# A change to a kernel

A Trainium2 kernel in raw Bass. Each change is traced through the code before it is run; then its result is given, and at the end why.

## The inputs

From the reference program:

~~~python
kernel_name = 'mk_decoder_preln_d2_seqx_r4_fde7f2'
~~~

The reference program's inputs, by name, type and shape:

~~~text
x: float32 [32, 256, 256]
ctx_768: float32 [32, 256, 192]
L0_attn_w_q: float32 [16, 16]
L0_attn_b_q: float32 [16, 16]
L0_attn_w_k: float32 [16, 16]
L0_attn_b_k: float32 [16, 16]
L0_attn_v_w: float32 [256, 256]
L0_attn_out_w: float32 [256, 256]
L0_xattn_Wq: float32 [256, 256]
L0_xattn_bq: float32 [256]
L0_xattn_Wk: float32 [192, 256]
L0_xattn_bk: float32 [256]
L0_xattn_Wv: float32 [192, 256]
L0_xattn_bv: float32 [256]
L0_xattn_Wo: float32 [256, 256]
L0_xattn_bo: float32 [256]
L0_ffn_Wg: float32 [256, 16]
L0_ffn_bg: float32 [16]
L0_ffn_W1: float32 [16, 256, 1024]
L0_ffn_b1: float32 [16, 1024]
L0_ffn_W2: float32 [16, 1024, 256]
L0_ffn_b2: float32 [16, 256]
L1_attn_Wq: float32 [256, 256]
L1_attn_Wk: float32 [256, 256]
L1_xattn_Wq: float32 [256, 256]
L1_xattn_Wk: float32 [192, 256]
L1_xattn_Wv: float32 [192, 256]
L1_xattn_Wo: float32 [256, 256]
L1_ffn_w_gate: float32 [704, 256]
L1_ffn_w_up: float32 [704, 256]
L1_ffn_w_down: float32 [256, 704]
~~~

## The kernel

This version passes the check below. Parts that the changes do not touch are left out, as marked.

~~~python
from contextlib import ExitStack
import math
import numpy as np
import concourse.bass as bass
import concourse.mybir as mybir
F32 = mybir.dt.float32
BF16 = mybir.dt.bfloat16
F16 = mybir.dt.float16
I32 = mybir.dt.int32
ALU = mybir.AluOpType
ACT = mybir.ActivationFunctionType
AX = mybir.AxisListType
P = 128
B = 32
S = 256
D = 256
DC = 192
H = 16
DH = D // H
TC = S // P
KC = D // P
E = 16
FH = 1024
CAP = B * S // E
FI = 704
BLK = 16
EPS = 1e-5
CLAMP = 10000.0
LUT = 1024
LUT_PER_RAD = LUT / (2.0 * math.pi)
SCALE = DH ** -0.5
# ... lines 32 to 34 left out
STACK3 = len(SLOTS3) * DH
STACK2 = len(SLOTS2) * 2 * DH
ATTEND = H + 4
class Box:
    pass
class Queue:
    def __init__(self, engine, before):
        self.engine, self.before, self.seen = engine, before, {}
    def wait_ge(self, sem, value):
        if value > self.seen.get(sem.name, 0):
            self.engine.wait_ge(sem, self.before.get(sem.name, 0) + value)
            self.seen[sem.name] = value
class Core:
    def __init__(self, nc, ctx):
        self.nc, self.ctx, self.memory = nc, ctx, ctx
        self.before, self.raised = {}, {}
# ... lines 51 to 53 left out
        self.banks = [ctx.enter_context(nc.psum_tensor(f"bank{i}", [P, 512], F32)) for i in range(8)]
        self.idle = ctx.enter_context(nc.semaphore("idle"))
        self.pool_made, self.dve_made, self.pe_made = (self.sem(f"made_by_{n}") for n in ("pool", "dve", "pe"))
# ... lines 57 to 61 left out
        self.bank_out = [(self.idle, 0)] * 8
        self.p_out = [(self.idle, 0)] * 8
    def sb(self, name, shape, dt=F32):
        return self.memory.enter_context(self.nc.sbuf_tensor(name, shape, dt))
    def ring(self, name, n, shape, dt=F32):
        return [self.sb(f"{name}{i}", shape, dt) for i in range(n)]
    def new_sem(self, name):
        return self.ctx.enter_context(self.nc.semaphore(name))
    def sem(self, name, raises=None):
        sem = self.idle_sems.pop() if self.idle_sems else self.new_sem(name)
        self.before[sem.name] = self.raised.get(sem.name, 0)
        for queue in (self.pe, self.dve, self.act, self.pool, self.sp):
            queue.seen.pop(sem.name, None)
        if raises is not None:
            self.raised[sem.name] = self.before[sem.name] + raises
            self.phase_sems.append(sem)
        return sem
    def step(self, sem, instruction):
        self.steps[sem.name] += 1
        instruction.then_inc(sem, 1)
    def all_of(self, sem):
        return sem, self.steps[sem.name]
    def pair(self, name, raises=None):
        return [self.sem(f"{name}{i}", raises) for i in range(2)]
def halves(t):
# ... lines 87 to 96 stand in the diff
def load(c, out, rows, **how):
    c.nc.sync.dma_start(out, rows, **how).then_inc(c.loaded, 16)
    c.loads += 1
def load_weights(c, name, ap, cols, dt=F32):
    rows = ap.shape[0]
    t = c.sb(name, [P, -(-rows // P), cols], dt)
    full = rows // P
# ... lines 104 to 110 stand in the diff
    load(c, t[:, :], ap)
    return t
def setup_constants(c):
    nc = c.nc
    k = c.consts = Box()
    k.ident, k.ident_bf = c.sb("ident", [P, P]), c.sb("ident_bf", [P, P], BF16)
    k.causal, k.ones = c.sb("causal", [P, P]), c.sb("ones", [P, P])
    k.mhalf = c.sb("mhalf", [P, 8])
# ... lines 119 to 148 stand in the diff
        pool.wait_ge(*c.all_of(c.pool_made))
# ... lines 150 to 155 stand in the diff
    x.v = c.ring("xa_v", 2, [P, TC, H, WIDE])
    s = x.s = Box()
# ... lines 158 to 166 left out
    s.split, s.rows_turned, s.rows = c.sem("xa_split"), c.sem("xa_rowT"), c.sem("xa_row")
# ... lines 168 to 190 left out
    x.rows = c.ring(f"xa{layer}_row", 2, [6 * H, S], BF16)
    x.raw, x.rec = c.sb(f"xa{layer}_raw", [P, 2, 2, S]), c.sb(f"xa{layer}_rec", [P, 2, TC, H // 2])
    x.o, x.o_t = c.sb(f"xa{layer}_o", [P, TC, D]), c.sb(f"xa{layer}_ot", [P, KC, S])
def dve_xa_stats(c, x, ready, value, b):
# ... lines 195 to 205 left out
    dve.tensor_scalar(c.xa.var[:, :], c.xa.mv[:, :, 1], EPS, None, ALU.add).then_inc(s.ln, 1)
def pool_xa_power(c, b):
    s = c.xa.s
    c.pool.wait_ge(s.ln, 4 * b + 3)
    c.nc.gpsimd.tensor_tensor(c.xa.rstd[:, :], c.xa.var[:, :], c.consts.mhalf[:, 0:TC], ALU.pow).then_inc(s.pow, 1)
# ... lines 211 to 231 left out
    c.bank_out[bank] = (s.xn_t, b + 1)
# ... lines 233 to 238 left out
    s, par = c.xa.s, b % 2
# ... lines 240 to 255 left out
    c.bank_out[bank] = (s.rest_q, b + 1)
# ... lines 257 to 261 left out
    c.bank_out[bank] = (s.rest_k, b + 1)
# ... lines 263 to 269 left out
def side_rest(c, bank, out, high, column):
# ... lines 271 to 273 left out
    for m in range(KC):
        last = c.nc.vector.scalar_tensor_tensor(out=out[:, m, :], in0=ps[:, m, :], scalar=column[:, m:m + 1],
# ... lines 276 to 316 left out
    s, par = c.xa.s, b % 2
# ... lines 318 to 322 left out
    s, par = c.xa.s, b % 2
# ... lines 324 to 339 left out
    c.bank_out[bank] = (s.v, b + 1)
def act_xa_values(c, bank, b):
    s, par = c.xa.s, b % 2
# ... lines 343 to 347 left out
    s, par, bank = c.xa.s, b % 2, 2 + n % 2
# ... lines 349 to 356 left out
    c.bank_out[bank] = (s.max_taken, 16 * b + n + 1)
# ... lines 358 to 370 left out
def act_xa_floor(c, b):
# ... lines 372 to 374 left out
    c.nc.scalar.activation(x.bound[:, 1], x.bound[:, 0], ACT.Exp, bias=c.consts.minus_clamp[:, 0:1],
                           scale=-SCALE).then_inc(s.floor, 1)
def pool_xa_split(c, src, kinds, b):
    s, x, pool = c.xa.s, c.xa, c.nc.gpsimd
    first, middle, last = (x.bound_parts[:, :, 0:kinds, n, :].rearrange("p c a h -> p a c h") for n in range(3))
# ... lines 380 to 403 left out
    c.bank_out[bank] = (s.rows, b + 1)
def act_xa_rows(c, bank, kinds, b):
    s, par = c.xa.s, b % 2
# ... lines 407 to 412 left out
    s, par = c.xa.s, b % 2
# ... lines 414 to 416 left out
    s, par, bank = c.xa.s, b % 2, 2 + n // 2 % 2
# ... lines 418 to 424 left out
    c.bank_out[bank] = (s.clipped, 8 * b + n // 2 + 1)
def pe_xa_score(c, b, n):
    s, par, bank = c.xa.s, b % 2, n % 2
# ... lines 428 to 434 left out
    c.bank_out[bank] = (s.exp, 16 * b + n + 1)
def act_xa_exp(c, b, n):
# ... lines 437 to 439 left out
    c.nc.scalar.activation(c.xa.p_beside[:, n // 2 % 4, :, n % 2, :], halves(c.banks[n % 2]), ACT.Exp,
                           scale=SCALE).then_inc(s.exp, 1)
# ... lines 442 to 476 left out
def act_xa_raw(c, b, half):
# ... lines 478 to 480 left out
    c.nc.scalar.activation(c.xa.raw[:, half], halves(c.banks[4 + half]), ACT.Copy).then_inc(s.raw, 1)
# ... lines 482 to 486 left out
    c.bank_out[bank] = (s.normed, 4 * b + 2 * half + 2)
def dve_xa_normalise(c, b, half):
# ... lines 489 to 491 left out
    c.nc.vector.reciprocal(x.rec[:, half], ps[:, :, :, DH]).then_inc(s.normed, 1)
    c.dve.wait_ge(s.normed, 4 * b + 2 * half + 1)
    c.dve.wait_ge(s.o_turned, b)
    c.nc.vector.tensor_tensor(x.o.rearrange("p c (h d) -> p c h d", d=DH)[:, :, heads, :], ps[:, :, :, 0:DH],
                              x.rec[:, half].unsqueeze(3).broadcast_to([P, TC, H // 2, DH]), ALU.mult).then_inc(s.normed, 1)
# ... lines 497 to 501 left out
    c.bank_out[bank] = (s.o_t, b + 1)
def act_xa_out_t(c, b):
# ... lines 504 to 506 left out
    c.nc.scalar.activation(c.xa.o_t[:, :, :], halves(c.banks[4]), ACT.Copy).then_inc(s.o_t, 1)
def pe_xa_project(c, bank, w, b):
# ... lines 509 to 511 left out
    token_matmuls(c, bank, c.xa.o_t, w.Wo).then_inc(s.projected, 1)
    c.bank_out[bank] = (s.added, b - B + 1)
def dve_xa_add(c, bank, residual, out, b):
    s = c.xa.s
    c.dve.wait_ge(s.projected, b + 1)
    c.nc.vector.tensor_tensor(out[:, :, :], halves(c.banks[bank]), residual[:, :, :], ALU.add).then_inc(s.added, 1)
def setup_rotary(c):
# ... lines 519 to 526 left out
    r.q_stack, r.k_stack = ([t.bitcast(F16)[0:STACK2, :].rearrange("p (h s) -> p h s", h=H) for t in ring]
                            for ring in (c.w1, c.w2))
# ... lines 529 to 531 left out
    s = r.s = Box()
# ... lines 533 to 535 left out
    s.index, s.wrapped, s.sine = c.sem("ra_idx", B), c.sem("ra_mod", B), c.sem("ra_sin", 3 * B)
    s.high, s.low = c.sem("ra_high", B), c.sem("ra_low", 4 * B)
    s.q_in, s.k_in = c.pair("ra_qs_in", 96 * B // 2), c.pair("ra_ks_in", 96 * B // 2)
    s.scored, s.exp, s.masked = c.sem("ra_score", 16 * B), c.sem("ra_exp", 16 * B), c.sem("ra_mask", 16 * B)
    s.summed, s.raw, s.raw_turned = c.sem("ra_pv", 4 * B), c.sem("ra_raw", 2 * B), c.sem("ra_rawT", 2 * B)
# ... lines 541 to 584 stand in the diff
    c.nc.sync.dma_start(c.ra.x[b % 4][:, :, :], rows).then_inc(s.x_in[b % 4], 16)
def dve_ra_stats(c, b):
    s, r, dve = c.ra.s, c.ra, c.nc.vector
    c.dve.wait_ge(s.x_in[b % 4], 16 * (b // 4 + 1))
    for k in range(TC):
        m = dve.bn_stats(r.stats[:, k, :], r.x[b % 4][:, k, :])
    m.then_inc(s.ln, 1)
    c.dve.wait_ge(s.ln, 4 * b + 1)
    for k in range(TC):
        m = dve.bn_aggr(r.mv[:, k, :], r.stats[:, k, :])
    m.then_inc(s.ln, 1)
    c.dve.wait_ge(s.ln, 4 * b + 2)
    dve.tensor_scalar(r.var[:, :], r.mv[:, :, 1], EPS, None, ALU.add).then_inc(s.ln, 1)
def pool_ra_power(c, b):
    s, r = c.ra.s, c.ra
    c.pool.wait_ge(s.ln, 4 * b + 3)
    c.nc.gpsimd.tensor_tensor(r.rstd[:, :], r.var[:, :], c.consts.mhalf[:, 0:TC], ALU.pow).then_inc(s.pow, 1)
def dve_ra_normed(c, b):
    s, r = c.ra.s, c.ra
    c.dve.wait_ge(s.pow, b + 1)
    c.dve.wait_ge(s.xn_turned, b)
    for k in range(TC):
        by_head = r.xn[:, k, :].rearrange("p (c d a) -> p a c d", c=KC, d=DH)
        m = c.nc.vector.tensor_scalar(by_head, r.x[b % 4][:, k, :].rearrange("p (a c d) -> p a c d", c=KC, d=DH),
                                      r.mv[:, k, 0:1], r.rstd[:, k:k + 1], ALU.subtract, ALU.mult)
    m.then_inc(s.ln, 1)
def pe_ra_turn(c, b):
    s, bank = c.ra.s, 7
    c.pe.wait_ge(s.ln, 4 * b + 4)
    c.pe.wait_ge(*c.bank_out[bank])
    turn(c, bank, c.ra.xn, [P, P]).then_inc(s.xn_turned, 1)
    c.bank_out[bank] = (s.index, b + 1)
def act_ra_xn_t(c, b):
    s = c.ra.s
    c.act.wait_ge(s.xn_turned, b + 1)
    c.act.wait_ge(s.v_made, b)
    c.nc.scalar.activation(c.ra.xn_t[:, :, :], halves(c.banks[7]), ACT.Copy).then_inc(s.xn_t, 1)
def pe_ra_values(c, b):
    s, bank = c.ra.s, 7
    c.pe.wait_ge(s.xn_t, b + 1)
    c.pe.wait_ge(*c.bank_out[bank])
    token_matmuls(c, bank, c.ra.xn_t, c.wa.Wv).then_inc(s.v_made, 1)
    c.bank_out[bank] = (s.v, b + 1)
def act_ra_values(c, b):
    s, par = c.ra.s, b % 2
# ... lines 630 to 632 left out
    c.nc.scalar.activation(c.ra.v[par][:, :, :, 0:DH], by_head, ACT.Copy).then_inc(s.v, 1)
def dve_ra_index(c, b):
    s, r, w, ps, dve = c.ra.s, c.ra, c.wa, halves(c.banks[7]), c.nc.vector
    c.dve.wait_ge(s.xn_t, b + 1)
    c.dve.wait_ge(s.low, 4 * b)
    for n, (scale, shift) in enumerate(((w.scale_q, w.shift_q), (w.scale_k, w.shift_k))):
        for k in range(KC):
            m = dve.tensor_scalar(r.index[:, n, k, :], ps[:, k, :], scale[:, k:k + 1], shift[:, k:k + 1], ALU.mult, ALU.add)
    m.then_inc(s.index, 1)
    c.dve.wait_ge(s.index, b + 1)
    whole = r.index.rearrange("p n c s -> p (n c s)")
    dve.tensor_scalar(whole, whole, LUT - 1, None, ALU.bitwise_and).then_inc(s.wrapped, 1)
def act_ra_sines(c, b):
    s, r, act = c.ra.s, c.ra, c.nc.scalar
    cosine, sine = (r.sine[:, a].rearrange("p n c s -> p (n c s)") for a in range(2))
    index = r.index.rearrange("p n c s -> p (n c s)")
    c.act.wait_ge(s.wrapped, b + 1)
    act.activation(cosine, index, ACT.Abs, bias=c.consts.minus_pi[:, 0:1], scale=2.0 * math.pi / LUT).then_inc(s.sine, 1)
    c.act.wait_ge(s.sine, 3 * b + 1)
    act.activation(cosine, cosine, ACT.Sin, bias=c.consts.quarter[:, 0:1], scale=-1.0).then_inc(s.sine, 1)
    act.activation(sine, index, ACT.Sin, bias=c.consts.minus_pi[:, 0:1], scale=2.0 * math.pi / LUT).then_inc(s.sine, 1)
def act_ra_high(c, b):
    s, r = c.ra.s, c.ra
    c.act.wait_ge(s.sine, 3 * b + 3)
    c.act.wait_ge(s.q_in[1 - b % 2], 96 * ((b + 1) // 2))
    c.act.wait_ge(s.k_in[1 - b % 2], 96 * ((b + 1) // 2))
    c.nc.scalar.activation(r.parts[:, :, 0].rearrange("p a n c s -> p a (n c s)"),
                           r.sine[:, :, :, :, :].rearrange("p a n c s -> p a (n c s)"), ACT.Copy).then_inc(s.high, 1)
def pool_ra_low(c, b, which):
    s, r = c.ra.s, c.ra
    c.pool.wait_ge(s.high, b + 1)
    for kind in range(2):
        c.nc.gpsimd.tensor_tensor(r.parts[:, kind, 1, which], r.sine[:, kind, which], r.parts[:, kind, 0, which],
                                  ALU.subtract).then_inc(s.low, 1)
def sp_ra_stack(c, b, which):
    s, r, par = c.ra.s, c.ra, b % 2
# ... lines 669 to 676 left out
    s, r, par, bank = c.ra.s, c.ra, b % 2, n % 2
# ... lines 678 to 685 left out
    c.bank_out[bank] = (s.exp, 16 * b + n + 1)
def act_ra_exp(c, b, n):
# ... lines 688 to 692 left out
    c.nc.scalar.activation(c.xa.p_after[:, n // 2 % 4, n % 2, 0:S + P], c.banks[n % 2][:, 0:S + P], ACT.Exp,
                           scale=1.0 / math.sqrt(2.0 * DH)).then_inc(s.exp, 1)
    c.p_out[n % 8] = (s.summed, 4 * b + n // 4 + 1)
def pool_ra_mask(c, b, n):
# ... lines 697 to 699 left out
    c.nc.gpsimd.affine_select(out=diagonal, in_=diagonal, compare_op=ALU.is_ge, fill=0.0, base=0,
                              pattern=[[0, TC], [1, P]], channel_multiplier=-1).then_inc(s.masked, 1)
# ... lines 702 to 720 left out
    c.bank_out[bank] = (s.normed, 4 * b + 2 * half + 2)
def dve_ra_normalise(c, b, half):
# ... lines 723 to 728 left out
    c.nc.vector.tensor_tensor(r.o.rearrange("p c (h d) -> p c h d", d=DH)[:, :, heads, :], ps[:, :, :, 0:DH],
                              r.rec[:, half].unsqueeze(3).broadcast_to([P, TC, H // 2, DH]), ALU.mult).then_inc(s.normed, 1)
# ... lines 731 to 735 left out
    c.bank_out[bank] = (s.o_t, b + 1)
def act_ra_out_t(c, b):
# ... lines 738 to 740 left out
    c.nc.scalar.activation(c.ra.o_t[:, :, :], halves(c.banks[4]), ACT.Copy).then_inc(s.o_t, 1)
def pe_ra_project(c, bank, b):
# ... lines 743 to 745 left out
    token_matmuls(c, bank, c.ra.o_t, c.wa.Wo).then_inc(s.projected, 1)
    c.bank_out[bank] = (s.added, b + 1)
def dve_ra_add(c, bank, b):
# ... lines 749 to 751 left out
    c.nc.vector.tensor_tensor(c.ra.x1[b % 4][:, :, :], halves(c.banks[bank]), c.ra.x[b % 4][:, :, :], ALU.add).then_inc(s.added, 1)
def pool_a_bias(c, b):
    s, x1 = c.ra.s, c.ra.x1[b % 4]
    c.pool.wait_ge(c.xa.s.ln, 4 * b + 4)
    c.pool.wait_ge(c.wx.biased, 1)
    c.nc.gpsimd.tensor_tensor(x1[:, :, :], x1[:, :, :], c.wx.bias[:, :].unsqueeze(1).broadcast_to([P, TC, D]),
                              ALU.add).then_inc(s.x1, 1)
def pe_a_project(c, bank, b):
# ... lines 760 to 762 left out
    token_matmuls(c, bank, c.xa.o_t, c.wx.Wo).then_inc(s.projected, 1)
    c.bank_out[bank] = (c.ra.s.ended, b + 1)
def dve_a_end(c, bank, b):
    s, r, par = c.ra.s, c.ra, b % 2
# ... lines 767 to 769 left out
    c.dve.wait_ge(c.rt.s.xn, b - 1)
    c.nc.vector.tensor_tensor(r.x2[par][:, :, :], halves(c.banks[bank]), r.x1[b % 4][:, :, :], ALU.add).then_inc(s.ended, 1)
def sp_a_end(c, rows, b):
    s, par = c.ra.s, b % 2
    c.sp.wait_ge(s.ended, b + 1)
    c.nc.sync.dma_start(rows, c.ra.x2[par][:, :, :]).then_inc(s.x2_out[par], 16)
# ... lines 776 to 779 left out
def setup_router(c, d):
# ... lines 781 to 785 left out
    r.wg, r.bg, r.countdown = c.sb("rt_wg", [P, KC, E]), c.sb("rt_bg", [P, TC, E]), c.sb("rt_down", [P, TC, E])
    r.diff, r.eq, r.hot, r.ex, r.pos = (c.sb("rt_" + n, [P, TC, E]) for n in ("diff", "eq", "hot", "ex", "pos"))
    r.mx, r.rank, r.place, r.sum, r.gate, r.base, r.over, r.at, r.keep = (
        c.sb("rt_" + n, [P, TC]) for n in ("mx", "rank", "place", "sum", "gate", "base", "over", "at", "keep"))
    r.before = c.ring("rt_before", 2, [P, TC, E])
    r.index = c.ring("rt_i", 3, [P, TC], I32)
    r.slots, r.gates = c.sb("rt_slots", [P, CHUNKS]), c.sb("rt_gates", [P, CHUNKS])
    r.slots_t, r.gates_t = r.xn_t[0:CHUNKS, 0, 0:P].bitcast(I32), r.xn_t[0:CHUNKS, 1, 0:P]
    s = r.s = Box()
    s.ln, s.pow, s.xn = c.sem("rt_ln", 3 * B), c.sem("rt_pow", B), c.sem("rt_xn_made", B)
    s.turned, s.xn_t, s.logits, s.ex, s.counts = (c.sem("rt_" + n, B) for n in ("xnT", "xnt", "logits", "ex", "counts"))
# ... lines 797 to 814 stand in the diff
    c.queue_parts = d["queue"].rearrange("(a n p) d -> a p n d", a=CLEARS, p=P)
def act_clear_queue(c, n):
    part = c.queue_parts[n]
    zeros = c.consts.zeros[:, :].unsqueeze(1).broadcast_to([P, part.shape[1], D])
    c.nc.scalar.dma_start(part, zeros).then_inc(c.queues_cleared, 16)
def dve_rt_stats(c, b):
    s, r, dve = c.rt.s, c.rt, c.nc.vector
# ... lines 822 to 831 left out
    dve.tensor_scalar(r.var[:, :], r.mv[:, :, 1], EPS, None, ALU.add).then_inc(s.ln, 1)
def pool_rt_power(c, b):
    s, r = c.rt.s, c.rt
    c.pool.wait_ge(s.ln, 3 * b + 3)
    c.nc.gpsimd.tensor_tensor(r.rstd[:, :], r.var[:, :], c.consts.mhalf[:, 0:TC], ALU.pow).then_inc(s.pow, 1)
# ... lines 837 to 844 left out
def pe_rt_turn(c, bank, b):
# ... lines 846 to 848 left out
    turn(c, bank, c.rt.xn[b % 3], [P, P]).then_inc(s.turned, 1)
    c.bank_out[bank] = (s.xn_t, b + 1)
def act_rt_xn_t(c, bank, b):
# ... lines 852 to 854 left out
    c.nc.scalar.activation(c.rt.xn_t[:, :, :], halves(c.banks[bank]), ACT.Copy).then_inc(s.xn_t, 1)
# ... lines 856 to 865 left out
    c.bank_out[bank] = (s.chain, 9 * b + 2)
def dve_rt_choose(c, bank, b):
# ... lines 868 to 873 left out
    dve.tensor_tensor(r.diff[:, :, :], logits, wide(r.mx[:, :], E), ALU.subtract).then_inc(s.chain, 1)
    c.dve.wait_ge(s.chain, at + 2)
    dve.scalar_tensor_tensor(out=r.eq[:, :, :], in0=r.diff[:, :, :], scalar=0.0, in1=r.countdown[:, :, :], op0=ALU.is_ge,
                             op1=ALU.mult).then_inc(s.chain, 1)
# ... lines 878 to 904 left out
    c.bank_out[bank] = (s.chain, 9 * b + 6)
def dve_rt_place(c, bank, b):
# ... lines 907 to 909 left out
    dve.tensor_tensor(r.pos[:, :, :], counts, r.hot[:, :, :], ALU.mult).then_inc(s.chain, 1)
    c.dve.wait_ge(s.ex, b + 1)
    dve.tensor_reduce(r.sum[:, :], r.ex[:, :, :], AX.X, ALU.add).then_inc(s.chain, 1)
    c.dve.wait_ge(s.chain, at + 6)
    dve.tensor_reduce(r.place[:, :], r.pos[:, :, :], AX.X, ALU.add).then_inc(s.chain, 1)
    c.dve.wait_ge(s.chain, at + 7)
    dve.reciprocal(r.gate[:, :], r.sum[:, :]).then_inc(s.chain, 1)
def pool_rt_place(c, b):
    s, r, pool, at = c.rt.s, c.rt, c.nc.gpsimd, 11 * b
    columns = slice(TC * b, TC * b + TC)
    c.pool.wait_ge(s.chain, 9 * b + 9)
    c.pool.wait_ge(s.placed, at + 2)
    pool.tensor_scalar(r.base[:, :], r.rank[:, :], -float(CAP), float(E * CAP - 1), ALU.mult, ALU.add).then_inc(s.placed, 1)
    pool.tensor_scalar(r.over[:, :], r.place[:, :], float(CAP), FAR, ALU.is_gt, ALU.mult).then_inc(s.placed, 1)
    pool.tensor_scalar(r.at[:, :], r.place[:, :], float(CAP), None, ALU.min).then_inc(s.placed, 1)
    pool.tensor_scalar(r.keep[:, :], r.place[:, :], float(CAP), None, ALU.is_le).then_inc(s.placed, 1)
    c.pool.wait_ge(s.placed, at + 6)
    pool.tensor_tensor(r.over[:, :], r.over[:, :], r.at[:, :], ALU.add).then_inc(s.placed, 1)
    pool.tensor_tensor(r.slots[:, columns], r.base[:, :], r.at[:, :], ALU.add).then_inc(s.placed, 1)
    pool.tensor_tensor(r.gates[:, columns], r.gate[:, :], r.keep[:, :], ALU.mult).then_inc(s.placed, 1)
    c.pool.wait_ge(s.placed, at + 9)
    pool.tensor_tensor(r.over[:, :], r.over[:, :], r.base[:, :], ALU.add).then_inc(s.placed, 1)
# ... lines 932 to 934 left out
def pool_rt_rows(c, queue, b):
# ... lines 936 to 938 left out
    for k in range(TC):
        c.nc.gpsimd.indirect_dma_start(
            queue, bass.IndirectOffsetOnAxis(ap=r.index[at][:, k:k + 1], axis=0), r.xn[at][:, k, :], None,
            bounds_check=queue.shape[0] - 1, oob_is_err=False).then_inc(s.rows_out[at], 16)
def router_stores(c, d):
# ... lines 944 to 954 left out
    for name, t in (("slots", r.slots_t), ("gates", r.gates_t)):
# ... lines 956 to 958 left out
        c.sp.wait_ge(s.rows_out[at], 32 * len(range(at, B, 3)))
ROUND_A = dict(pe=82, dve=41, act=52, pool=29, sp=8)
# ... lines 961 to 969 stand in the diff
        for b, k in due(n, period, (693, 698, 709, 710)):
            pe_ra_sum(c, b, k)
        for b, _ in due(n, period, (704,)):
            pe_ra_turn_sums(c, b, 0)
        for b, _ in due(n, period, (708,)):
            pe_xa_keys(c, 6, c.wx, b)
        for b, _ in due(n, period, (713,)):
            pe_ra_turn_sums(c, b, 1)
        for b, _ in due(n, period, (717,)):
            pe_ra_turn_out(c, b)
        for b, _ in due(n, period, (721,)):
            pe_ra_project(c, 6, b)
        for b, _ in due(n, period, (735,)):
            pe_xa_turn(c, 6, b)
        for b, _ in due(n, period, (746,)):
            pe_xa_queries(c, 6, c.wx, b)
        for b, _ in due(n, period, (765,)):
# ... lines 987 to 989 left out
        for b, _ in due(n, period, (871,)):
# ... lines 991 to 997 left out
        for b, _ in due(n, period, (918,)):
            pe_xa_turn_sums(c, b, 0)
        for b, _ in due(n, period, (925,)):
            pe_xa_turn_sums(c, b, 1)
        for b, _ in due(n, period, (934,)):
            pe_xa_turn_out(c, b)
        for b, _ in due(n, period, (948,)):
            pe_a_project(c, 6, b)
        for b, _ in due(n, period, (970,)):
            pe_rt_turn(c, 0, b)
        for b, _ in due(n, period, (974,)):
            pe_rt_logits(c, 3, b)
        for b, _ in due(n, period, (983,)):
            pe_rt_counts(c, 3, b)
# ... lines 1012 to 1022 stand in the diff
        for b, _ in due(n, period, (363,)):
            dve_xa_rest_k(c, 6, c.wx, b)
        for b, _ in due(n, period, (364,)):
            dve_ra_normalise(c, b, 1)
        for b, _ in due(n, period, (367,)):
            dve_ra_add(c, 6, b)
        for b, _ in due(n, period, (368,)):
            dve_xa_stats(c, c.ra.x1[b % 4], c.ra.s.added, b + 1, b)
        for b, _ in due(n, period, (370,)):
            dve_xa_normed(c, c.ra.x1[b % 4], b)
        for b, _ in due(n, period, (382,)):
# ... lines 1034 to 1036 left out
        for b, _ in due(n, period, (439,)):
# ... lines 1038 to 1040 left out
        for b, _ in due(n, period, (469,)):
            dve_xa_normalise(c, b, 0)
        for b, _ in due(n, period, (471,)):
            dve_xa_normalise(c, b, 1)
        for b, _ in due(n, period, (482,)):
            dve_a_end(c, 6, b)
        for b, _ in due(n, period, (484,)):
            dve_rt_stats(c, b)
        for b, _ in due(n, period, (494,)):
            dve_rt_choose(c, 3, b)
        for b, _ in due(n, period, (497,)):
            dve_rt_place(c, 3, b)
# ... lines 1053 to 1063 stand in the diff
        for b, k in due(n, period, (422, 423, 425, 427, 428, 430, 431, 433, 435, 437, 438, 440, 441, 443, 445, 446)):
            act_ra_exp(c, b, k)
        for b, _ in due(n, period, (439,)):
            act_ra_raw(c, b, 0)
        for b, _ in due(n, period, (447,)):
            act_xa_high_k(c, 6, c.wx, b)
        for b, _ in due(n, period, (448,)):
            act_ra_raw(c, b, 1)
        for b, _ in due(n, period, (452,)):
            act_ra_out_t(c, b)
        for b, _ in due(n, period, (465,)):
            act_xa_middle_k(c, b)
        for b, _ in due(n, period, (466,)):
            act_xa_xn_t(c, 6, b)
        for b, _ in due(n, period, (473,)):
            act_xa_high_q(c, 6, c.wx, b)
        for b, _ in due(n, period, (481,)):
            act_xa_middle_q(c, b)
        for b, _ in due(n, period, (486,)):
            act_xa_values(c, 6, b)
        for b, _ in due(n, period, (546,)):
            act_xa_floor(c, b)
        for b, _ in due(n, period, (548,)):
# ... lines 1087 to 1089 left out
        for b, _ in due(n, period, (573,)):
            act_xa_raw(c, b, 0)
        for b, _ in due(n, period, (580,)):
            act_xa_raw(c, b, 1)
        for b, _ in due(n, period, (588,)):
            act_xa_out_t(c, b)
        for b, _ in due(n, period, (612,)):
            act_rt_xn_t(c, 0, b)
        for b, _ in due(n, period, (619,)):
            act_rt_exp(c, b)
# ... lines 1100 to 1110 stand in the diff
        for b, _ in due(n, period, (253,)):
            pool_xa_power(c, b)
        for b, _ in due(n, period, (255,)):
            pool_xa_low_k(c, b)
        for b, _ in due(n, period, (276,)):
            pool_xa_low_q(c, b)
        for b, _ in due(n, period, (286,)):
            pool_a_bias(c, b)
        for b, _ in due(n, period, (302,)):
            pool_xa_split_both(c, b)
        for b, _ in due(n, period, (337,)):
            pool_rt_power(c, b)
        for b, _ in due(n, period, (339,)):
            pool_rt_normed(c, b)
        for b, _ in due(n, period, (341,)):
            pool_rt_before(c, b)
        for b, _ in due(n, period, (343,)):
            pool_rt_place(c, b)
        for b, _ in due(n, period, (345,)):
            pool_rt_rows(c, d["queue"], b)
def sp_phase_a(c, d):
# ... lines 1132 to 1138 stand in the diff
        for b, _ in due(n, period, (24,)):
            sp_ra_stack(c, b, 1)
        for b, _ in due(n, period, (25,)):
            sp_xa_context(c, d["ctx_t"][b], b)
        for b, _ in due(n, period, (35,)):
            sp_xa_stack_k(c, b)
        for b, _ in due(n, period, (38,)):
            sp_xa_stack_q(c, b)
        for b, _ in due(n, period, (45,)):
            sp_xa_max_rows(c, b)
        for b, _ in due(n, period, (68,)):
# ... lines 1150 to 1161 stand in the diff
    pool_phase_a(c, d)
    sp_phase_a(c, d)
# ... lines 1164 to 1166 left out
WIDTHS = [min(P, FI - k * P) for k in range(FC)]
HALF = FI // 2
def fp4_scratch(c, name, cols):
    t = Box()
    t.v, t.power = c.sb(name + "_v", [P, cols]), c.sb(name + "_p", [P, cols])
    t.scale, t.inverse = c.sb(name + "_s", [P, cols // BLK]), c.sb(name + "_i", [P, cols // BLK])
# ... lines 1173 to 1179 left out
def dve_fp4_step(c, sem, at, n, src, t):
    dve = c.nc.vector
    v, power, scale, inverse = fp4_views(t, src)
# ... lines 1183 to 1200 left out
def fp4_last_step(queue, sem, at, n, src, dst, t):
    v, power, scale, _ = fp4_views(t, src)
    queue.wait_ge(sem, at + n)
# ... lines 1204 to 1212 left out
    x.Wq, x.Wo = c.sb("wx1_Wq", [P, KC, D]), c.sb("wx1_Wo", [P, KC, D])
    x.Wk, x.Wv = c.sb("wx1_Wk", [P, KC, D]), c.sb("wx1_Wv", [P, KC, D])
    x.bq = x.bk = None
# ... lines 1216 to 1218 left out
def raw_weights(c):
# ... lines 1220 to 1222 left out
    s.loaded, s.quant = c.sem("weights_in", 16 * 11), c.sem("weights_fp4", 30)
# ... lines 1224 to 1229 left out
def sp_weights(c, d):
    f, x, s = c.ff, c.wx, c.ff.ws
    full = FI // P * P
# ... lines 1233 to 1263 left out
    c.bank_out[bank] = (s.copied, n + 1)
# ... lines 1265 to 1291 left out
    par = e % 2
# ... lines 1293 to 1296 left out
    par = e % 2
# ... lines 1298 to 1312 left out
    s, r, par = c.ex.s, c.ex, e % 2
# ... lines 1314 to 1323 left out
    s, r, par, bank = c.ex.s, c.ex, e % 2, 6 + k
# ... lines 1325 to 1329 left out
    c.bank_out[bank] = (s.x_t, 2 * e + k + 1)
# ... lines 1331 to 1336 left out
    s, r, par, bank = c.ex.s, c.ex, e % 2, m1 % 4
# ... lines 1338 to 1344 left out
    c.bank_out[bank] = (s.hid_dve if m1 % 2 else s.hid_act, 4 * e + m1 // 2 + 1)
def act_c_hidden(c, e, m1):
    s, r, par = c.ex.s, c.ex, e % 2
# ... lines 1348 to 1350 left out
    c.nc.scalar.activation(r.hid[par][:, m1, :], c.banks[m1 % 4][:, :], ACT.Relu,
                           bias=r.b1[par][:, m1:m1 + 1]).then_inc(s.hid_act, 1)
def dve_c_hidden(c, e, m1):
    s, r, par = c.ex.s, c.ex, e % 2
# ... lines 1355 to 1360 left out
    s, r, par, bank = c.ex.s, c.ex, e % 2, 4 + q % 2
# ... lines 1362 to 1368 left out
    c.bank_out[bank] = (s.y, 4 * e + q + 1)
def dve_c_out(c, e, q):
    s, r, par = c.ex.s, c.ex, e % 2
# ... lines 1372 to 1375 left out
    s, par = c.ex.s, e % 2
# ... lines 1377 to 1416 left out
def sp_phase_c(c, d):
    queue, answer = (d[n].rearrange("(e c p) d -> e p c d", e=E, p=P) for n in ("queue", "expert_out"))
# ... lines 1419 to 1428 left out
    for par in range(2):
# ... lines 1430 to 1438 left out
G, Q = 4, 4
STEPS_D = S // (G * Q)
def setup_positions(c):
# ... lines 1442 to 1453 left out
    pool.affine_select(out=by_item, in_=by_item, compare_op=ALU.not_equal, fill=1.0, base=0, pattern=[[0, B], [-1, Q]],
                       channel_multiplier=1).then_inc(s.picked, 1)
# ... lines 1456 to 1495 left out
def sp_d_load(c, d, t):
    s, r, at = c.sa.s, c.sa, t % 4
    rows = d["x2"].rearrange("b (t q g) d -> t b q g d", g=G, q=Q)
    slots, gates = (d[n].rearrange("(b t q g) -> t b q g", b=B, g=G, q=Q) for n in ("slots", "gates"))
# ... lines 1500 to 1849 left out
def act_e_last_hid_t(c, tc):
    s, hid_t = c.ff.s, c.ff.hid_t
    c.act.wait_ge(s.down, LAST)
    for n, (lo, hi) in enumerate(TURNED_BY):
        ps = c.banks[2 + 2 * tc + n][:, :].rearrange("p (k t) -> p k t", t=P)
        full = hi if WIDTHS[hi - 1] == P else hi - 1
# ... lines 1856 to 2054 left out
def kernel(**inputs):
    import concourse.bacc as bacc
    from concourse.bass_utils import run_bass_kernel_spmd
    given = {k: np.ascontiguousarray(v) for k, v in inputs.items()}
    def by_feature(w):
        n = w.reshape(-1, H // 2, 2, DH)
        return np.ascontiguousarray(n.transpose(0, 2, 3, 1).reshape(-1, D))
    def by_turn(w):
        return np.ascontiguousarray(w.reshape(H // 2, 2, DH, -1).transpose(1, 2, 0, 3).reshape(D, -1))
# ... lines 2064 to 2071 stand in the diff
    for k in ("L0_xattn_Wq", "L0_xattn_Wk", "L1_xattn_Wq", "L1_xattn_Wk"):
        arrays[k] = by_feature(given[k])
    for k in ("L0_xattn_bq", "L0_xattn_bk"):
        arrays[k] = columns(by_feature(given[k]))
    arrays["L0_xattn_bv"] = columns(given["L0_xattn_bv"])
    for k in ("L0_xattn_Wv", "L0_xattn_Wo", "L0_xattn_bo", "L0_ffn_Wg", "L0_ffn_bg", "L0_ffn_W1",
              "L0_ffn_W2", "L0_ffn_b2", "L1_attn_Wq", "L1_attn_Wk", "L1_xattn_Wv", "L1_xattn_Wo", "L1_ffn_w_gate", "L1_ffn_w_up",
              "L1_ffn_w_down"):
        arrays[k] = given[k]
    arrays["L0_ffn_b1"] = np.ascontiguousarray(given["L0_ffn_b1"].reshape(E, FH // P, P).transpose(0, 2, 1))
# ... lines 2082 to 2088 left out
~~~

## The check

Each version is built for the chip and then run in the instruction-level simulator with its race detector on. The run must end, and the outputs must be finite and agree with the reference within bounds. A version can fail by a data race, a semaphore race, a deadlock, NaN or inf, wrong values, a read of memory that it has not written, or a refusal by the build. The simulator fills memory that was never written with NaN and refuses most reads of bytes that still belong to an earlier tile.

## Change 1, to the kernel above

~~~diff
--- before.py
+++ after.py
@@ -87,10 +87,10 @@
     return t.rearrange("p (c n) -> p c n", c=2)
 def item(t, lag, n=B):
     return t - lag if 0 <= t - lag < n else None
-def due(n, period, slots, items=B):
+def due(n, period, slots, items=B, first=0):
     for k, slot in enumerate(slots):
         b, off = divmod(n - slot, period)
-        if off == 0 and 0 <= b < items:
+        if off == 0 and first <= b < items:
             yield b, k
 def begin_loads(c, name):
     c.loaded, c.loads = c.sem(name), 0
@@ -104,7 +104,6 @@
     load(c, t[:, 0:full, :], ap[0:full * P, :].rearrange("(k p) n -> p k n", p=P))
     if rows % P:
         load(c, t[0:rows % P, full, :], ap[full * P:rows, :])
-        c.nc.vector.memset(t[rows % P:P, full, :], 0.0)
     return t
 def load_small(c, name, shape, ap, dt=F32):
     t = c.sb(name, shape, dt)
@@ -119,30 +118,33 @@
     k.zeros = c.sb("zeros", [P, D])
     k.minus_pi, k.quarter, k.minus_clamp = (c.sb(n, [P, 1]) for n in ("minus_pi", "quarter", "minus_clamp"))
     k.pick = c.sb("pick", [6 * H, H, P], BF16)
-    def step(instruction):
-        c.step(c.pool_made, instruction)
-        nc.gpsimd.wait_ge(*c.all_of(c.pool_made))
-    step(nc.gpsimd.memset(k.ones[:, :], 1.0))
-    step(nc.gpsimd.memset(k.ident[:, :], 0.0))
-    step(nc.gpsimd.affine_select(out=k.ident[:, :], in_=k.ident[:, :], compare_op=ALU.not_equal, fill=1.0,
-                                 base=0, pattern=[[-1, P]], channel_multiplier=1))
-    step(nc.gpsimd.tensor_copy(k.ident_bf[:, :], k.ident[:, :]))
-    step(nc.gpsimd.affine_select(out=k.causal[:, :], in_=k.ones[:, :], compare_op=ALU.is_ge, fill=0.0,
-                                 base=0, pattern=[[1, P]], channel_multiplier=-1))
-    step(nc.gpsimd.memset(k.mhalf[:, :], -0.5))
-    step(nc.gpsimd.memset(k.minus_pi[:, :], -math.pi))
-    step(nc.gpsimd.memset(k.quarter[:, :], 0.5 * math.pi))
-    step(nc.gpsimd.memset(k.minus_clamp[:, :], -CLAMP))
-    step(nc.gpsimd.memset(k.zeros[:, :], 0.0))
-    for queue in (c.pe, c.dve, c.act):
+    c.step(c.pool_made, nc.gpsimd.memset(k.ident[:, :], 0.0))
+    c.step(c.pool_made, nc.gpsimd.memset(k.mhalf[:, :], -0.5))
+    c.step(c.pool_made, nc.gpsimd.memset(k.minus_pi[:, :], -math.pi))
+    c.step(c.pool_made, nc.gpsimd.memset(k.quarter[:, :], 0.5 * math.pi))
+    c.step(c.pool_made, nc.gpsimd.memset(k.minus_clamp[:, :], -CLAMP))
+    nc.gpsimd.wait_ge(*c.all_of(c.pool_made))
+    c.step(c.pool_made, nc.gpsimd.affine_select(out=k.ident[:, :], in_=k.ident[:, :], compare_op=ALU.not_equal, fill=1.0,
+                                                base=0, pattern=[[-1, P]], channel_multiplier=1))
+    nc.gpsimd.wait_ge(*c.all_of(c.pool_made))
+    for queue in (c.pe, c.act):
         queue.wait_ge(*c.all_of(c.pool_made))
-    x = c.xa
-    for par in range(2):
-        step(nc.gpsimd.memset(x.v[par][:, :, :, :], 0.0))
-        step(nc.gpsimd.memset(x.v[par][:, :, :, DH:DH + 1], 1.0))
-        c.step(c.dve_made, nc.vector.memset(x.k_stack[par][STACK3:STACK3 + 3, :, :], -1.0))
-        c.step(c.dve_made, nc.vector.memset(x.ctx[par][DC - P:P, 1, :], 0.0))
-def setup_pick(c):
+def pool_more_constants(c):
+    k, pool = c.consts, c.nc.gpsimd
+    for v in (*c.ra.v, *c.xa.v):
+        c.step(c.pool_made, pool.memset(v[:, :, :, :], 0.0))
+    c.step(c.pool_made, pool.memset(k.ones[:, :], 1.0))
+    c.step(c.pool_made, pool.tensor_copy(k.ident_bf[:, :], k.ident[:, :]))
+    c.step(c.pool_made, pool.memset(k.zeros[:, :], 0.0))
+    c.step(c.pool_made, pool.memset(c.rt.before[0][:, 0, :], 0.0))
+    pool.wait_ge(*c.all_of(c.pool_made))
+    for v in (*c.ra.v, *c.xa.v):
+        c.step(c.pool_made, pool.memset(v[:, :, :, DH:DH + 1], 1.0))
+    c.step(c.pool_made, pool.affine_select(out=k.causal[:, :], in_=k.ones[:, :], compare_op=ALU.is_ge, fill=0.0,
+                                           base=0, pattern=[[1, P]], channel_multiplier=-1))
+    k.made = c.all_of(c.pool_made)
+    pool.wait_ge(*k.made)
+def pool_pick(c):
     k, pool = c.consts, c.nc.gpsimd
     c.step(c.pool_made, pool.memset(k.pick[:, :, :], 0.0))
     for part in range(3, 6):
@@ -150,6 +152,22 @@
         c.step(c.pool_made, pool.affine_select(out=k.pick[:, :, :], in_=k.pick[:, :, :], compare_op=ALU.not_equal, fill=1.0,
                                                base=-part * H, pattern=[[-1, H], [0, P]], channel_multiplier=1))
     k.pick_made = c.all_of(c.pool_made)
+def dve_more_constants(c):
+    nc, x, r = c.nc, c.xa, c.rt
+    for w in (c.wx.Wk, c.wx.Wv):
+        c.step(c.dve_made, nc.vector.memset(w[DC - P:P, 1, :], 0.0))
+    for par in range(2):
+        c.step(c.dve_made, nc.vector.memset(x.ctx[par][DC - P:P, 1, :], 0.0))
+    for e in range(E):
+        c.step(c.dve_made, nc.vector.memset(r.countdown[:, :, e:e + 1], float(E - e)))
+    c.dve.wait_ge(*c.consts.made)
+    c.dve.wait_ge(c.loaded, 16 * c.loads)
+    for k in range(KC):
+        c.step(c.dve_made, nc.vector.tensor_scalar(c.wx.bv_wide[:, k, :], c.consts.ones[:, :], c.wx.bv[:, k:k + 1], None, ALU.mult))
+    c.wx.widened = c.all_of(c.dve_made)
+    for par in range(2):
+        c.step(c.dve_made, nc.vector.memset(x.k_stack[par][STACK3:STACK3 + 3, :, :], -1.0))
+    c.dve.wait_ge(*c.all_of(c.dve_made))
 def setup_cross(c):
     x = c.xa = Box()
     x.ctx, x.k_stack = c.ring("xa_ctx", 2, [P, 2, S]), c.ring("xa_ks", 2, [STACK3 + 3, H, S], BF16)
@@ -541,44 +559,45 @@
     s.normed, s.o_turned, s.o_t = c.sem("ra_nrm", 4 * B), c.sem("ra_oT", B), c.sem("ra_ot", B)
     s.projected, s.added, s.ended = c.sem("ra_oproj", B), c.sem("ra_res", B), c.sem("a_end", B)
     s.x1, s.x2_out = c.sem("x1_biased", B), c.pair("x2_out", 16 * B // 2)
-    for par in range(2):
-        c.step(c.pool_made, c.nc.gpsimd.memset(r.v[par][:, :, :, :], 0.0))
-        c.nc.gpsimd.wait_ge(*c.all_of(c.pool_made))
-        c.step(c.pool_made, c.nc.gpsimd.memset(r.v[par][:, :, :, DH:DH + 1], 1.0))
 def setup_layer0(c, d):
-    nc = c.nc
-    w = c.wa = Box()
+    w, x = c.wa, c.wx
     begin_loads(c, "layer0_in")
     w.Wv, w.Wo = load_weights(c, "wa_v", d["L0_attn_v_w_t"], D), load_weights(c, "wa_o", d["L0_attn_out_w_t"], D)
-    w.scale_q, w.scale_k = (load_small(c, "wa_s" + n, [P, KC], d["L0_attn_w_" + n]) for n in "qk")
-    w.shift_q, w.shift_k = (load_small(c, "wa_b" + n, [P, KC], d["L0_attn_b_" + n]) for n in "qk")
-    x = c.wx = Box()
     x.Wq, x.Wk, x.Wv, x.Wo = (load_weights(c, "wx0_" + n, d["L0_xattn_" + n], D) for n in ("Wq", "Wk", "Wv", "Wo"))
-    x.bq, x.bk, bv = (load_small(c, "bx0_" + n, [P, KC], d["L0_xattn_b" + n]) for n in "qkv")
-    bo, x.bias = load_small(c, "bx0_o", [P, D], d["L0_xattn_bo"].partition_broadcast(P)), c.sb("bx0_all", [P, D])
-    bv_wide = c.sb("bx0_vw", [P, KC, P])
-    nc.vector.wait_ge(c.loaded, 16 * c.loads)
+    x.bq, x.bk, x.bv = (load_small(c, "bx0_" + n, [P, KC], d["L0_xattn_b" + n]) for n in "qkv")
+    x.bo, x.bias = load_small(c, "bx0_o", [P, D], d["L0_xattn_bo"].partition_broadcast(P)), c.sb("bx0_all", [P, D])
+    x.bv_wide = c.sb("bx0_vw", [P, KC, P])
+    x.biased = c.sem("bx0_made", 1)
+def setup_turns(c, d):
+    w = c.wa = Box()
+    c.wx = Box()
+    sp_ra_load(c, d["x"].rearrange("b (c p) d -> b p c d", p=P)[0], 0)
+    begin_loads(c, "turns_in")
+    w.turns = load_small(c, "wa_turns", [P, 4 * KC], d["L0_attn_turns"])
+    w.loaded = c.loaded, 16 * c.loads
+    w.scale_q, w.scale_k, w.shift_q, w.shift_k = (w.turns[:, n * KC:(n + 1) * KC] for n in range(4))
+def dve_turns(c):
+    scale, shift, dve = c.wa.turns[:, 0:2 * KC], c.wa.turns[:, 2 * KC:4 * KC], c.nc.vector
     def step(instruction):
         c.step(c.dve_made, instruction)
-        nc.vector.wait_ge(*c.all_of(c.dve_made))
-    for s, b in ((w.scale_q, w.shift_q), (w.scale_k, w.shift_k)):
-        step(nc.vector.scalar_tensor_tensor(out=s[:, :], in0=s[:, :], scalar=-1.0, in1=s[:, :], op0=ALU.mult, op1=ALU.max))
-        step(nc.vector.tensor_scalar(s[:, :], s[:, :], 1.0, None, ALU.add))
-        step(nc.vector.reciprocal(s[:, :], s[:, :]))
-        step(nc.vector.tensor_scalar(s[:, :], s[:, :], LUT_PER_RAD, None, ALU.mult))
-        step(nc.vector.tensor_scalar(b[:, :], b[:, :], LUT_PER_RAD, float(LUT // 2), ALU.mult, ALU.add))
+        c.dve.wait_ge(*c.all_of(c.dve_made))
+    c.dve.wait_ge(*c.wa.loaded)
+    c.step(c.dve_made, dve.tensor_scalar(shift, shift, LUT_PER_RAD, float(LUT // 2), ALU.mult, ALU.add))
+    step(dve.scalar_tensor_tensor(out=scale, in0=scale, scalar=-1.0, in1=scale, op0=ALU.mult, op1=ALU.max))
+    step(dve.tensor_scalar(scale, scale, 1.0, None, ALU.add))
+    step(dve.reciprocal(scale, scale))
+    step(dve.tensor_scalar(scale, scale, LUT_PER_RAD, None, ALU.mult))
+def pe_bias(c):
+    x, tensor = c.wx, c.nc.tensor
+    c.pe.wait_ge(*x.widened)
+    c.pe.wait_ge(*c.bank_out[6])
     for k in range(KC):
-        step(nc.vector.tensor_scalar(bv_wide[:, k, :], c.consts.ones[:, :], bv[:, k:k + 1], None, ALU.mult))
-    for sem in (c.dve_made, c.pool_made):
-        c.pe.wait_ge(*c.all_of(sem))
-    c.pe.wait_ge(c.loaded, 16 * c.loads)
-    for k in range(KC):
-        nc.tensor.matmul(c.banks[7][:, 0:D], bv_wide[:, k, :], x.Wo[:, k, :], start=(k == 0), stop=False)
-    c.step(c.pe_made, nc.tensor.matmul(c.banks[7][:, 0:D], c.consts.ident[:, :], bo[:, :], start=False, stop=True))
+        tensor.matmul(c.banks[6][:, 0:D], x.bv_wide[:, k, :], x.Wo[:, k, :], start=(k == 0), stop=False)
+    c.step(c.pe_made, tensor.matmul(c.banks[6][:, 0:D], c.consts.ident[:, :], x.bo[:, :], start=False, stop=True))
+    c.bank_out[6] = (x.biased, 1)
+def act_bias(c):
     c.act.wait_ge(*c.all_of(c.pe_made))
-    x.biased = c.sem("bx0_made", 1)
-    nc.scalar.activation(x.bias[:, :], c.banks[7][:, 0:D], ACT.Copy).then_inc(x.biased, 1)
-    c.bank_out[7] = (x.biased, 1)
+    c.nc.scalar.activation(c.wx.bias[:, :], c.banks[6][:, 0:D], ACT.Copy).then_inc(c.wx.biased, 1)
 def sp_ra_load(c, rows, b):
     s = c.ra.s
     c.sp.wait_ge(s.added, b - 3)
@@ -797,18 +816,11 @@
     s.chain, s.placed = c.sem("rt_chain", 9 * B), c.sem("rt_placed", 11 * B)
     s.rows_out = [c.new_sem(f"rt_rows_out{i}") for i in range(3)]
     s.all_turned, s.all_out, s.stored = c.sem("rt_all_turned", 1), c.sem("rt_all_out", 2), c.sem("rt_stored", 32)
-    begin_loads(c, "router_in")
     load(c, r.wg[:, :, :], d["L0_ffn_Wg"].rearrange("(k p) e -> p k e", p=P))
     c.step(c.dve_made, nc.vector.memset(r.bg[:, :, :], 0.0))
     nc.sync.wait_ge(*c.all_of(c.dve_made))
     for k in range(TC):
         load(c, r.bg[0:1, k, :], d["L0_ffn_bg"].partition_broadcast(1))
-    for e in range(E):
-        c.step(c.dve_made, nc.vector.memset(r.countdown[:, :, e:e + 1], float(E - e)))
-    c.step(c.pool_made, nc.gpsimd.memset(r.before[0][:, 0, :], 0.0))
-    nc.vector.wait_ge(*c.all_of(c.dve_made))
-    nc.gpsimd.wait_ge(*c.all_of(c.pool_made))
-    nc.tensor.wait_ge(c.loaded, 16 * c.loads)
 CLEARS = 4
 def setup_queues(c, d):
     c.queues_cleared = c.sem("queues_cleared")
@@ -961,9 +973,9 @@
 def pe_phase_a(c):
     period = ROUND_A["pe"]
     for n in range((B - 1) * period + 984):
-        for b, _ in due(n, period, (552,)):
+        for b, _ in due(n, period, (552,), first=1):
             pe_ra_turn(c, b)
-        for b, _ in due(n, period, (580,)):
+        for b, _ in due(n, period, (580,), first=1):
             pe_ra_values(c, b)
         for b, k in due(n, period, (670, 671, 676, 677, 680, 685, 686, 690, 691, 695, 697, 700, 701, 703, 705, 706)):
             pe_ra_score(c, b, k)
@@ -1012,11 +1024,11 @@
 def dve_phase_a(c):
     period = ROUND_A["dve"]
     for n in range((B - 1) * period + 498):
-        for b, _ in due(n, period, (237,)):
+        for b, _ in due(n, period, (237,), first=2):
             dve_ra_stats(c, b)
-        for b, _ in due(n, period, (276,)):
+        for b, _ in due(n, period, (276,), first=1):
             dve_ra_normed(c, b)
-        for b, _ in due(n, period, (293,)):
+        for b, _ in due(n, period, (293,), first=1):
             dve_ra_index(c, b)
         for b, _ in due(n, period, (362,)):
             dve_ra_normalise(c, b, 0)
@@ -1053,11 +1065,11 @@
 def act_phase_a(c):
     period = ROUND_A["act"]
     for n in range((B - 1) * period + 620):
-        for b, _ in due(n, period, (353,)):
+        for b, _ in due(n, period, (353,), first=1):
             act_ra_xn_t(c, b)
-        for b, _ in due(n, period, (368,)):
+        for b, _ in due(n, period, (368,), first=1):
             act_ra_sines(c, b)
-        for b, _ in due(n, period, (374,)):
+        for b, _ in due(n, period, (374,), first=1):
             act_ra_high(c, b)
         for b, _ in due(n, period, (384,)):
             act_ra_values(c, b)
@@ -1100,11 +1112,11 @@
 def pool_phase_a(c, d):
     period = ROUND_A["pool"]
     for n in range((B - 1) * period + 346):
-        for b, _ in due(n, period, (183,)):
+        for b, _ in due(n, period, (183,), first=2):
             pool_ra_power(c, b)
-        for b, _ in due(n, period, (204,)):
+        for b, _ in due(n, period, (204,), first=1):
             pool_ra_low(c, b, 0)
-        for b, _ in due(n, period, (222,)):
+        for b, _ in due(n, period, (222,), first=1):
             pool_ra_low(c, b, 1)
         for b, k in due(n, period, (230, 231, 232, 234, 235, 236, 237, 238, 239, 240, 242, 243, 245, 246, 248, 249)):
             pool_ra_mask(c, b, k)
@@ -1132,7 +1144,7 @@
     x_rows, x2_rows = (d[n].rearrange("b (c p) d -> b p c d", p=P) for n in ("x", "x2"))
     period = ROUND_A["sp"]
     for n in range((B - 1) * period + 69):
-        for b, _ in due(n, period, (2,)):
+        for b, _ in due(n, period, (2,), first=1):
             sp_ra_load(c, x_rows[b], b)
         for b, _ in due(n, period, (23,)):
             sp_ra_stack(c, b, 0)
@@ -1150,12 +1162,38 @@
             sp_a_end(c, x2_rows[b], b)
     for par in range(2):
         c.sp.wait_ge(c.ra.s.x2_out[par], 16 * (B // 2))
+def begin_phase_a(c):
+    dve_ra_stats(c, 0)
+    pool_ra_power(c, 0)
+    dve_turns(c)
+    dve_ra_normed(c, 0)
+    pe_ra_turn(c, 0)
+    act_ra_xn_t(c, 0)
+    dve_ra_index(c, 0)
+    act_ra_sines(c, 0)
+    c.pe.wait_ge(c.loaded, 16 * c.loads)
+    pe_ra_values(c, 0)
+    pool_more_constants(c)
+    dve_ra_stats(c, 1)
+    dve_more_constants(c)
+    pe_bias(c)
+    act_bias(c)
+    c.pe.wait_ge(*c.all_of(c.dve_made))
+    c.pe.wait_ge(*c.consts.made)
+    c.act.wait_ge(*c.consts.made)
+    c.act.wait_ge(c.loaded, 16 * c.loads)
+    act_ra_high(c, 0)
+    pool_ra_low(c, 0, 0)
+    pool_ra_power(c, 1)
+    pool_ra_low(c, 0, 1)
+    pool_pick(c)
 def phase_a(c, d):
     cross_tiles(c, 0)
     setup_rotary(c)
+    setup_turns(c, d)
     setup_layer0(c, d)
     setup_router(c, d)
-    setup_pick(c)
+    begin_phase_a(c)
     pe_phase_a(c)
     dve_phase_a(c)
     act_phase_a(c)
@@ -2064,8 +2102,8 @@
     def columns(w):
         return np.ascontiguousarray(w.reshape(2, P).T)
     arrays = {"x": given["x"], "ctx_t": np.ascontiguousarray(given["ctx_768"].transpose(0, 2, 1))}
-    for k in ("L0_attn_w_q", "L0_attn_b_q", "L0_attn_w_k", "L0_attn_b_k"):
-        arrays[k] = columns(by_turn(given[k]))
+    arrays["L0_attn_turns"] = np.ascontiguousarray(
+        np.concatenate([columns(by_turn(given["L0_attn_" + k])) for k in ("w_q", "w_k", "b_q", "b_k")], 1))
     for k in ("L0_attn_v_w", "L0_attn_out_w"):
         arrays[k + "_t"] = np.ascontiguousarray(given[k].T)
     arrays["L0_attn_v_w_t"] = by_turn(arrays["L0_attn_v_w_t"])
~~~

### Trace

1. The diff, hunk by hunk.
 - `due` gains `first=0`.
 - `load_weights` loses its DVE memset of the padding rows.
 - `setup_constants` keeps five Pool memsets and the identity. `ones`, `ident_bf`, `causal`, `zeros`, the `xa.v` fills, the `k_stack` rows and the `ctx` rows move to `pool_more_constants` and `dve_more_constants`. `setup_pick` becomes `pool_pick`.
 - `setup_rotary` loses the `ra.v` fills.
 - `setup_layer0` becomes loads only. The four rotary columns become one tile `turns`, [128, 8], loaded under `turns_in`. The bias product moves from bank 7 to bank 6.
 - `setup_router` shares `layer0_in` and loses the `countdown` and `before[0]` fills and its PE wait.
 - The phase loops skip item 0, or items 0 and 1, for the stages that `begin_phase_a` issues.
 - The host concatenates four column pairs into `L0_attn_turns`.

2. Padding rows. DC = 192, so Wk and Wv have `rows % P` = 64 and `full` = 1. The removed memset covered `t[64:128, 1, :]`; the new one covers `w[DC - P:P, 1, :]`, also 64:128. The DMA writes partitions 0:64 of that chunk, so the two are disjoint. Wv, Wq and Wo with 256 rows have no remainder. Key matmuls are in `pe_phase_a`, after `c.pe.wait_ge(*c.all_of(c.dve_made))`. Layer 1 allocates `wx1_Wk` directly with `c.sb`, so it did not use this memset.

3. Reduced Pool constants. The five memsets go to different tiles. The wait for 5 stands before `affine_select` on `ident`, and PE and ACT wait for 6. ACT's first users, `act_ra_sines(0)`, read `minus_pi` and `quarter`, both within the first 5. Pool reads `mhalf` in `pool_ra_power(0)` after its own wait for 6. DVE no longer waits here; does it read a Pool constant early? Stats, turns, normed and index read `x`, `stats`, `turns`, `mv`, `rstd`, `index` and bank 7 only. `ones` is read after `c.dve.wait_ge(*c.consts.made)`.

4. `pool_more_constants`. Four `v` tiles are zeroed, then `ones`, `ident_bf`, `zeros` and `before[0][:, 0, :]` are written. The wait on all of them precedes the overlapping column `DH:DH + 1` memsets and `causal`, which reads `ones`. The Trainium skill's GPSIMD page says consecutive Pool instructions are no barrier between cores; every overlap here has the semaphore wait. ACT writes `v[..., 0:DH]` in the phase loop, after `c.act.wait_ge(*c.consts.made)`. PE waits for the same value before scores, sums and the causal or bf16 identity uses.

5. `turns`. The columns are w_q 0:2, w_k 2:4, b_q 4:6, b_k 6:8; `range(4)` names them scale_q, scale_k, shift_q, shift_k. These agree. `dve_turns` waits for 16 on `turns_in`, updates `shift` (columns 4:8), then `scale` (0:4) four times. The `step` after the first scale operation waits for both increments, and each later in-place operation follows a wait. That covers the same-engine read after write that the skill's VectorE page warns of. The arithmetic, 1/(|w| + 1) times `LUT_PER_RAD`, is unchanged.

6. DVE sequence on `ra.ln`. Stats(0) raises 1, 2, 3; normed(0) raises 4; stats(1) raises 5, 6, 7. Could `bn_aggr` of item 1 overwrite `mv` while normed(0) reads it? It waits for `4 * 1 + 1` = 5, past normed(0)'s 4. Could `var` be overwritten before Pool reads it? normed(0) waited for `pow` 1. Power(1) waits for `ln` 7, after normed(0) finished with `rstd`. In the loop normed(1) is at 276 + 41 = 317 and stats(2) at 237 + 82 = 319, so `mv` of item 1 is used first. A middle item 15 has 891 against 893 for stats(16). Items 31 end as before; `first` changes nothing there.

7. Pool order. Power(0), constants, low(0,0), power(1), low(0,1), pick. The old loop had 204, 212, 222, the same order. `low` totals 4 after item 0, which `dve_ra_index(1)` at 334 awaits. `pick_made` is still computed by `pool_pick`, before `pe_phase_a` is emitted.

8. Bank 7. Turn(0) waits for idle 0; ACT copies and raises `xn_t`; DVE index(0) waits for `xn_t` 1, so the two readers do not collide; values(0) waits for `index` 1. `bank_out[7]` becomes (`v`, 1). Turn(1) at 82 + 552 = 634 waits for it, and `act_ra_values(0)` at 384 precedes `act_ra_xn_t(1)` at 405. The old (`biased`, 1) guard is not needed, since the bias product left this bank.

9. Bank 6. `pe_bias` waits for `widened` and idle 0. Its operands are `bv_wide` (waited), Wo and bo (PE waited for all of `layer0_in` before values(0)) and `ident`. Two matmuls plus the identity one form one group with `start` only at k = 0. ACT reads after `pe_made`; the next bank 6 owner inherits (`biased`, 1), consumed through `bank_out`. The `k_stack` memsets come after `widened` is taken, and PE waits for the full `dve_made` later.

10. Loads. Does merging the router loads leave a partial count? `16 * c.loads` is evaluated in `begin_phase_a`, after `setup_router` has added wg and both bg rows, so PE, DVE and ACT wait for the full total. The bg row loads wait for the DVE memset, which DVE issues before stats(0). No intermediate total of this shared semaphore is used.

11. Deadlock. DVE stats(1) waits for `x_in[1]`. SP issues load(1) at n = 10, before stack(0) at 23 that needs `low`; the wait in load(1) is on `added` at -2, which emits nothing. ACT bias waits for PE bias, which waits for DVE widening, which waits for Pool constants and stats(1). Pool reached its constants after power(0), needing only `ln` 3. ACT high(0) needs `q_in[1]` at 0. Pool low(0,0) waits for that high. No edge returns to an earlier instruction.

12. SP and the moved DVE fills. SP writes `ctx` and `k_stack`, which DVE also fills. `ctx` fills are partitions 64:128 of chunk 1, outside the 192 context rows. The `k_stack` fills are rows from STACK3 on. The lines of `sp_xa_context` and `sp_xa_stack_k` are left out; the tile shapes put the head rows below STACK3. `countdown` is filled by DVE and covered by DVE's last wait.

13. `zeros`. `act_clear_queue` reads it by DMA from ACT. Its call site and that of `setup_queues` are left out. If it is issued after `begin_phase_a`, ACT's wait on `consts.made` covers it; if before, ACT has waited only for 6 and `zeros` is unwritten. The printed lines do not decide this, so it stays a residual risk.

14. Names and space. `c.wa` and `c.wx` are made in `setup_turns`, before `setup_layer0`; `c.rt` exists before `begin_phase_a`. `x.biased` is made in `setup_layer0`. Four [128, 2] tiles become one [128, 8], so space does not grow.

15. Weighing. No printed line yields a failure. The riskiest new access is stats(1) issued early against the shared `mv` and `var`; `c.dve.wait_ge(s.ln, 4 * b + 1)` with normed(0)'s wait on `pow` closes it. The open point is the unseen place of the queue clears. The forecast is a pass.

Verdict before the run: it passes the check (chance of passing: 80 in 100).

### Result

The version passed the check.

## Why change 1 passed

A near version failed with a data race:

~~~text
RaceCondition: Single-core race (core 0)
READ(wa_v) without proper synchronization with prior op WRITE(wa_v) that updates layer0_in to 16, but this READ only waited on layer0_in >= 0. The prior op is SDMA packets on HWDGE queue of SP (qSPDynamicHW) engines 0,1,2,3,4,5,6,7,8,9,10,11,12,13,14,15 (#2 on engine 0).
Prior Instruction I-63 :  SP DMACopy out=[dt.float32@wa_v_set:[[512, 128], [256, 2], [1, 256]]] in=[dt.float32@in_L0_attn_v_w_t_set:[[256, 128], [32768, 2], [1, 256]]] queue=qSPDynamicHW mode=Copy oob_is_err=True cce_op=AluOpType.bypass single_packet=False ant_dge_precooked=True  update:S[layer0_in]+=16
[cut]
~~~

From that version to this one:

~~~diff
--- before.py
+++ after.py
@@ -591,5 +591,4 @@
     x, tensor = c.wx, c.nc.tensor
     c.pe.wait_ge(*x.widened)
-    c.pe.wait_ge(c.loaded, 16 * c.loads)
     c.pe.wait_ge(*c.bank_out[6])
     for k in range(KC):
@@ -1173,4 +1172,5 @@
     dve_ra_index(c, 0)
     act_ra_sines(c, 0)
+    c.pe.wait_ge(c.loaded, 16 * c.loads)
     pe_ra_values(c, 0)
     pool_more_constants(c)
~~~

A place that is easy to break is the first value projection. `begin_phase_a` emits `pe_ra_values(c, 0)` early, and its `token_matmuls(c, bank, c.ra.xn_t, c.wa.Wv)` reads `wa_v`, which SP's DMA fills under `layer0_in`. Inside that function PE waits only for `s.xn_t` and `c.bank_out[bank]`; neither says anything about the weight load. The line that keeps it right is `c.pe.wait_ge(c.loaded, 16 * c.loads)` directly before the call. It asks for the whole total: 12 loads from `setup_layer0` and 3 from `setup_router`, 15 in all, 240 increments.

The near version held the same wait in `pe_bias`, which is emitted after `pe_ra_values(c, 0)`. The message matches: the READ of `wa_v` "only waited on layer0_in >= 0" while the DMA raises it to 16. The printed part of the message does not name the reading instruction; in the printed code the only use of `wa_v` that PE reaches before the wait in `pe_bias` is the matmul of values(0). In the kernel before the change, PE waited for the loads in `setup_layer0`, before phase A.

The rule comes from the message and the Trainium skill's DMA page: data has landed only once the full completion increment has arrived. Moving the wait forward also covers Wo and bo in `pe_bias`, later on the same queue.

The trace in hindsight. The forecast was right. Step 10, with the remark in step 9 that PE waited for `layer0_in` "before values(0)", decided it. Neither step names `wa_v` as the tile read there, and step 15 ranks stats(1) as the riskiest access; the near version's run shows the weight read was a place that really breaks.

Recounted: 5 and 6 on `pool_made`, `ln` 1 to 7, slots 317 against 319 and 891 against 893, 634, 384 against 405, 334, load(1) at 10.

Step 12 rested partly on left-out stack and context lines, step 13 on the left-out clear calls. The pass settles both for the check; a chip run is not run.

To carry over. When the first item's stages are hoisted ahead of the remaining setup, list every DMA-loaded weight each hoisted stage reads and check that its engine's queue waits for the full load total before that stage, not merely before a later one.
